# A change to a kernel

A Trainium2 kernel in raw Bass. Each change is traced through the code before it is run; then its result is given, and at the end why.

## The inputs

From the reference program:

~~~python
kernel_name = 'mk_vit_tower_d1_tok_img256_03ee64'
~~~

The reference program's inputs, by name, type and shape:

~~~text
x: float32 [4, 256, 56, 56]
L0_tok_w1: float32 [768, 256]
L0_tok_b1: float32 [768]
L0_tok_w2: float32 [256, 256]
L0_tok_b2: float32 [256]
L0_tok_pos_emb: float32 [7, 7]
L0_attn_qkv_w: float32 [256, 768]
L0_attn_qkv_b: float32 [768]
L0_attn_proj_w: float32 [256, 256]
L0_attn_proj_b: float32 [256]
L0_attn_rpb_table: float32 [127, 8]
L0_ffn_attention_mask: float32 [8, 1, 1, 4096]
L0_ffn_wr: float32 [256, 1]
L0_ffn_br: float32 [1]
L0_ffn_w1: float32 [256, 1024]
L0_ffn_b1: float32 [1024]
L0_ffn_w2: float32 [1024, 256]
L0_ffn_b2: float32 [256]
~~~

## The kernel

This version passes the check below. Parts that the changes do not touch are left out, as marked.

~~~python
from contextlib import ExitStack
import concourse.bass as bass
from concourse import mybir
ALU = mybir.AluOpType
# ... lines 5 to 10 stand in the diff
CT = C // 128
SIDE = 56
N = SIDE * SIDE
NH = 8
DH = C // NH
WS = 4
GROUP = SIDE // 2 * WS
UNIT = 2 * GROUP
UNITS = B * N // UNIT
HALFROW = SIDE // 2
CH = 448
CHUNKS = B * N // CH
PER_IMAGE = N // CH
QT = 112
NQ = CH // QT
G = 2
HG = NH // G
FIRST = 64
KT = 1 + (N - FIRST) // 128
SLOTS = 5
STACK = 3 * DH
HID = 4 * C
HT = HID // 128
KEEP = max(1, N // 2) - 1
# ... lines 35 to 37 left out
def view(dram, offset, dims):
    return bass.AP(dram.tensor, offset, dims)
ONE = 1
def start_counts(nc, sems, more=None):
    with nc.Block() as block:
        @block.vector
        def _(dve):
            for s in sems:
                dve.sem_inc(s, ONE)
            for s, uses in (more or {}).items():
                dve.sem_inc(s, uses)
def setup_tables(nc, d):
    with ExitStack() as ctx:
        sb = lambda n, s, t=F32: ctx.enter_context(nc.sbuf_tensor(n, s, t))
        sem = lambda n: ctx.enter_context(nc.semaphore(n))
# ... lines 53 to 63 left out
        def table(v, offset, dims):
# ... lines 65 to 125 left out
def window_attention(nc, d):
    with ExitStack() as ctx:
        sb = lambda n, s, t=F32: ctx.enter_context(nc.sbuf_tensor(n, s, t))
        ps = lambda n, s: ctx.enter_context(nc.psum_tensor(n, s, F32))
        sems = []
        def sem(name):
            sems.append(ctx.enter_context(nc.semaphore(name)))
            return sems[-1]
# ... lines 134 to 136 left out
        ident = sb("ident", [128, 128])
        ones = sb("ones", [GROUP, DH])
        tab = sb("tab", [GROUP, 2, CT, GROUP])
        tab_odd = sb("tab_odd", [GROUP, 2, CT, GROUP])
        xT = [sb(f"xT{i}", [128, CT, UNIT]) for i in range(2)]
# ... lines 142 to 153 left out
        consts_in, id_zero, id_set, ones_set, odd_in = (
            sem("consts_in"), sem("id_zero"), sem("id_set"), sem("ones_set"), sem("odd_in"))
# ... lines 156 to 168 left out
        def _(sp):
            sp.dma_start(w[:, :, :], d.w_tok.rearrange("(t p) n -> p t n", p=128)).then_inc(consts_in, 16)
            sp.dma_start(bias_col[:, :], d.b_tok[0:2 * C].rearrange("(t p) -> p t", p=128),
                         allow_slow_non_contiguous=True).then_inc(consts_in, 16)
# ... lines 173 to 183 left out
            def store(m, u):
                sp.wait_ge(normalized, ONE + 4 * m + 2 * u + 2)
                sp.dma_start(d.a1[2 * m + u], oT[u][:, :, :]).then_inc(o_out[u], 16)
            def load(m, u):
                sp.wait_ge(qkv_ready, ONE + JOBS * (2 * m + u + 1))
                sp.dma_start(xT[u][:, :, :], d.x[2 * m + u + 2]).then_inc(x_in[u], 16)
# ... lines 190 to 255 left out
            def turn(n, half):
                k = 2 * n + half
                pe.wait_ge(prob_ready, ONE + k + 1)
                pe.wait_ge(o_kept, ONE + k)
                for h in range(NH):
                    mm = nc.tensor.transpose(ps_t[0:GROUP, h // 4, (h % 4) * GROUP:(h % 4 + 1) * GROUP],
                                             prob[half][:, h, :], ident[0:GROUP, 0:GROUP])
                mm.then_inc(t_ready, 1)
# ... lines 264 to 395 left out
        sb = lambda n, s, t=F32: ctx.enter_context(nc.sbuf_tensor(n, s, t))
        ps = lambda n, s: ctx.enter_context(nc.psum_tensor(n, s, F32))
        sems = []
        def sem(name):
            sems.append(ctx.enter_context(nc.semaphore(name)))
            return sems[-1]
# ... lines 402 to 406 left out
        ident = sb("ident2", [128, 128])
# ... lines 408 to 415 left out
        xn = sb("xn", [QT, NQ, C])
        xnT = sb("xnT", [128, CT, CH])
        full = [sb(f"full{i}", [128, CH]) for i in range(2)]
        hi = [sb(f"hi{i}", [128, CH], F32R) for i in range(2)]
        lo = [sb(f"lo{i}", [128, CH], F32R) for i in range(2)]
        v = sb("v_rows", [QT, NQ, C])
        ps_h = ps("ps_h", [128, 2, 512])
        ps_x = ps("ps_x", [128, 2, 512])
        ps_q = ps("ps_q2", [128, 2, 512])
        ps_v = ps("ps_v", [128, 2, 512])
        consts_in, id_zero, id_set, half_set = sem("consts_in2"), sem("id_zero2"), sem("id_set2"), sem("half_set")
        a_in = [sem(f"a_in{i}") for i in range(2)]
        h_ready, h_kept, h_out = sem("h_ready"), sem("h_kept"), sem("h_out")
        stats_ready, mv_ready, veps_ready, rstd_ready, xn_ready = (
            sem("stats_ready"), sem("mv_ready"), sem("veps_ready"), sem("rstd_ready"), sem("xn_ready"))
        xT_ready, xT_kept, q_ready, full_ready, hi_ready, lo_ready, parts_out = (
            sem("xT_ready"), sem("xT_kept"), sem("q_ready"), sem("full_ready"), sem("hi_ready"), sem("lo_ready"),
            [sem(f"parts_out{i}") for i in range(2)])
# ... lines 434 to 447 left out
            def load(m, i):
                for u in range(2):
                    sp.dma_start(aT[i][:, u, :, :], d.a1[2 * m + u]).then_inc(a_in[i], 16)
# ... lines 451 to 501 left out
            def hidden(m, i):
                pe.wait_ge(a_in[i], ONE + 16 * (m - i) + 32)
                pe.wait_ge(h_kept, ONE + 2 * m)
                for r in range(NQ):
                    for c in range(CT):
                        mm = nc.tensor.matmul(ps_h[0:QT, r // 2, (r % 2) * C:(r % 2 + 1) * C],
                                              aT[i][:, r // 2, c, (r % 2) * QT:(r % 2 + 1) * QT], w_out[:, c, :],
                                              start=(c == 0), stop=(c == CT - 1))
                    if r % 2:
                        mm.then_inc(h_ready, 1)
            def turn(m):
                pe.wait_ge(xn_ready, ONE + NQ * (m + 1))
                pe.wait_ge(xT_kept, ONE + CT * m)
                for c in range(CT):
                    for r in range(NQ):
                        mm = nc.tensor.transpose(ps_x[:, c, r * QT:(r + 1) * QT], xn[:, r, c * 128:(c + 1) * 128],
                                                 ident[0:QT, 0:QT])
                    mm.then_inc(xT_ready, 1)
# ... lines 520 to 616 left out
BLK = 128
# ... lines 618 to 620 left out
TILE_BLOCK = [7 * s // 2 for s in range(PER_IMAGE)]
# ... lines 622 to 633 left out
        at = entries.index(e)
# ... lines 635 to 643 left out
    slots = [[(e, 0) for e in range(a, z)] for a, z in zip(begins, ends)]
    slots[-1] += [(e, 1) for e in range(SPILLS[-1])]
    return entries, slots
def full_attention(nc, d):
    with ExitStack() as ctx:
        sb = lambda n, s, t=F32: ctx.enter_context(nc.sbuf_tensor(n, s, t))
        ps = lambda n, s: ctx.enter_context(nc.psum_tensor(n, s, F32))
        sems = []
        def sem(name):
            sems.append(ctx.enter_context(nc.semaphore(name)))
            return sems[-1]
# ... lines 655 to 661 left out
        ident = sb("ident3", [128, 128])
        ident_r = sb("ident_r", [128, 128], F32R)
        ones = sb("ones3", [128, 2, DH])
# ... lines 665 to 678 left out
        id_zero, id_set, idr_set, ones_set, rows_set, tops_set = (
            sem("id_zero3"), sem("id_set3"), sem("idr_set"), sem("ones_set3"), sem("rows_set"), sem("tops_set"))
# ... lines 681 to 685 left out
        o_kept, den_kept, recip_done, out_ready = sem("o_kept3"), sem("den_kept"), sem("recip_done"), sem("out_ready")
        out_out = [sem(f"out_out{u}") for u in range(2)]
        HALVES = PER_IMAGE * PHASES
        TILES = HG * KT
# ... lines 690 to 695 left out
        entries, slots = max_entries()
# ... lines 697 to 715 left out
        FIRST_ROUND = 0
# ... lines 717 to 782 left out
            def store(x):
                sp.wait_ge(out_ready, ONE + x.h + 1)
                sp.dma_start(d.a2[G * PER_IMAGE * x.b + G * x.s + x.g], out[x.v][:, :]).then_inc(out_out[x.v], 16)
# ... lines 786 to 866 left out
        def _(pe):
# ... lines 868 to 885 left out
            def weigh(x, t):
# ... lines 887 to 891 left out
                for j in range(HG):
                    mm = nc.tensor.matmul(ps_o[j * DH:(j + 1) * DH, 0:CH], values[x.u][:, t, j * DH:(j + 1) * DH],
                                          prob[:, t % SLOTS, j, :], start=(t == 0), stop=(t == KT - 1))
                mm.then_inc(tile_used, 1)
            def total(x, k):
                if k == 0:
                    pe.wait_ge(den_kept, ONE + x.h)
                else:
                    pe.wait_ge(summed, ONE + x.h * ADDS_HALF + sum(ADDS[:k]))
                for j in range(HG):
                    moving = prob[:, 0, j, :] if k == 0 else tile_sum[(k - 1) % 2][:, j, :]
                    mm = nc.tensor.matmul(ps_d[j * DH:(j + 1) * DH, 0:CH], ones[:, int(k > 0), :], moving,
                                          start=(k == 0), stop=(k == SUMS))
                mm.then_inc(d_used, 1)
            def fill(y, e, next_phase):
# ... lines 907 to 910 left out
                if kind == "turn":
                    pair, = what
                    pe.wait_ge(shift_ready, ONE + 2 * PER_IMAGE * p + 2 * group + pair + 1)
                    base = TILE_BLOCK[group]
# ... lines 915 to 929 left out
                at = 4 * BLK if ahead else BLK * (r - TILE_BLOCK[group])
                rows = min(BLK, N - BLK * r)
# ... lines 932 to 935 left out
                mm = nc.tensor.matmul(o[:, 0:CH], tile[0:STACK, j, at:at + rows], keys[u][0:STACK, j, c * CH:(c + 1) * CH],
                                      start=True, stop=not corner, skip_group_check=corner)
                if corner:
                    mm = nc.tensor.matmul(o[:, CH - BLK:CH], corner_hi[:, j, :], ident_r[:, :],
# ... lines 940 to 953 left out
            def half(x):
                y = after(x)
                slot = [(e, n) for e, n in slots[y.s] if not (n and last_phase(y))] if x.has_next else []
                done = 0
# ... lines 958 to 983 left out
        def _(act):
# ... lines 985 to 988 left out
            def half(x):
                for t in range(KT):
                    at, k = keys_of(t)
# ... lines 992 to 1008 left out
        def _(dve):
            def take(y, e, next_phase):
# ... lines 1011 to 1020 left out
                rows = min(BLK, N - BLK * r)
# ... lines 1022 to 1041 left out
            def half(x):
                y = after(x)
                slot = [(e, n) for e, n in slots[y.s] if not (n and last_phase(y))] if x.has_next else []
                pieces = [scores * len(slot) // TILES for scores in RECIP_SCORES]
                for at in range(len(slot) + 1):
# ... lines 1047 to 1051 left out
                    if at < len(slot):
                        take(y, *slot[at])
            nc.vector.memset(tops[:, :, :, :], 0.0).then_inc(tops_set, 1)
            nc.vector.memset(shift[:, :, :, :], 0.0).then_inc(tops_set, 1)
            nc.vector.memset(ones[0:FIRST, 0, :], 1.0).then_inc(ones_set, 1)
            nc.vector.memset(ones[FIRST:128, 0, :], 0.0).then_inc(ones_set, 1)
            for u in range(2):
                nc.vector.memset(values[u][FIRST:128, 0, :], 0.0).then_inc(ones_set, 1)
            nc.vector.memset(prob[FIRST:128, 0, :, :], 0.0).then_inc(ones_set, 1)
            dve.wait_ge(tops_set, ONE + 2)
            for e in range(slots[0][-1][0] + 1):
                take(Half(FIRST_ROUND, 0), e, 0)
            halves(dve, half)
            end = HALVES - 1
# ... lines 1066 to 1079 stand in the diff
        sems = []
        def sem(name):
            sems.append(ctx.enter_context(nc.semaphore(name)))
            return sems[-1]
        w = sb("w_proj", [128, CT, C])
# ... lines 1085 to 1091 stand in the diff
        h1b = sb("h1_biased", [QT, NQ, C])
        h2 = [sb(f"h2{i}", [QT, NQ, C]) for i in range(2)]
        stats = sb("stats4", [QT, NQ, 6])
# ... lines 1095 to 1097 left out
        rstd = sb("rstd4", [QT, NQ])
        xn = [sb(f"xn4{i}", [QT, NQ, C]) for i in range(2)]
        base = [sb(f"base{i}", [QT, NQ, C]) for i in range(2)]
# ... lines 1101 to 1116 stand in the diff
            sp.dma_start(w[:, :, :], d.w_proj.rearrange("(t p) n -> p t n", p=128)).then_inc(consts_in, 16)
            sp.dma_start(bias[:, :, :], view(d.b_proj, 0, [[0, QT], [0, NQ], [1, C]])).then_inc(consts_in, 16)
            sp.dma_start(w_gate[:, :], view(d.w_gate, 0, [[0, QT], [1, C]])).then_inc(consts_in, 16)
            sp.dma_start(b_gate[:, :], view(d.b_gate, 0, [[0, QT], [1, 1]])).then_inc(consts_in, 16)
            def load(m, i):
                for g in range(G):
                    sp.dma_start(aT[i][:, g, :], d.a2[2 * m + g]).then_inc(a_in[i], 16)
# ... lines 1124 to 1130 stand in the diff
                for i in range(2):
                    m = 2 * m2 + i
                    sp.wait_ge(biased, ONE + m + 1)
                    sp.wait_ge(h_ready, ONE + 2 * m + 2)
                    load(m + 2, i)
                    store(m, i)
            store(CHUNKS - 2, 0)
# ... lines 1138 to 1154 stand in the diff
            def add_bias(m, i):
                pool.wait_ge(a_in[i], ONE + 24 * (m - i) + 48)
                pool.wait_ge(h_kept, ONE + 2 * m)
                nc.gpsimd.tensor_tensor(h1b[:, :, :], h1[i][:, :, :], bias[:, :, :], ALU.add).then_inc(biased, 1)
# ... lines 1159 to 1161 left out
            def add_base(m, i):
                pool.wait_ge(xn_ready, ONE + NQ * (m + 1))
                pool.wait_ge(base_out[i], ONE + 8 * (m - i))
                nc.gpsimd.tensor_tensor(base[i][:, :, :], h2[i][:, :, :], xn[i][:, :, :], ALU.add).then_inc(base_ready, 1)
            add_bias(0, 0)
            with pool.Fori(0, CHUNKS // 2 - 1) as m2:
                for i in range(2):
                    m = 2 * m2 + i
# ... lines 1170 to 1175 left out
            root(CHUNKS - 1)
            add_base(CHUNKS - 1, 1)
# ... lines 1178 to 1223 stand in the diff
                                            h1b[:, 2 * a:2 * a + 2, :].rearrange("p r c -> p (r c)"),
                                            ALU.add).then_inc(h_kept, 1)
                dve.wait_ge(h_kept, ONE + 2 * m + 2)
# ... lines 1227 to 1229 left out
                nc.vector.tensor_tensor(both[:, :, :], stats[:, :, 1:3], stats[:, :, 4:6], ALU.add).then_inc(mv_ready, 1)
                nc.vector.tensor_tensor(apart[:, :], stats[:, :, 1], stats[:, :, 4], ALU.subtract).then_inc(mv_ready, 1)
                dve.wait_ge(mv_ready, ONE + 5 * m + 2)
                nc.vector.tensor_scalar(mean[:, :], both[:, :, 0], 0.5, None, ALU.mult).then_inc(mv_ready, 1)
                nc.vector.tensor_scalar(within[:, :], both[:, :, 1], 1.0 / C, EPS, ALU.mult,
                                        ALU.add).then_inc(mv_ready, 1)
                nc.vector.scalar_tensor_tensor(out=between[:, :], in0=apart[:, :], scalar=0.25, in1=apart[:, :],
                                               op0=ALU.mult, op1=ALU.mult).then_inc(mv_ready, 1)
# ... lines 1238 to 1244 stand in the diff
                for r in range(NQ):
                    dve.wait_ge(xn_ready, ONE + NQ * m + r + 1)
                    nc.vector.tensor_tensor_reduce(product[:, r, :], xn[i][:, r, :], w_gate[:, :], 1.0, 0.0, ALU.mult,
                                                   ALU.add, dots[:, r:r + 1]).then_inc(dots_ready, 1)
                dve.wait_ge(dots_ready, ONE + NQ * (m + 1))
                nc.vector.tensor_scalar(gates, dots[:, :], b_gate[:, 0:1], None, ALU.add).then_inc(gate_ready, 1)
            flat = gate[:, :, :].rearrange("p b i -> p (b i)")
            with dve.Fori(0, CHUNKS // 2) as m2:
# ... lines 1253 to 1430 stand in the diff
    def scratch(name, shape, dt=F32):
        return nc.dram_tensor(name, shape, dt, kind="Internal").ap()
    d.win_bias = scratch("win_bias", [4, GROUP, GROUP])
    d.negs = scratch("negs", [28, 28])
    d.skew = scratch("skew", [NH * 128 * 257])
    d.corner = scratch("corner_parts", [G, 128, 2, HG, 128])
    d.a1 = scratch("window_out", [UNITS, 128, CT, UNIT])
    d.h1 = scratch("hidden1", [CHUNKS, QT, NQ, C])
    d.q = scratch("q_parts", [G, 2, 128, B * N])
    d.k = scratch("k_parts", [G, 2, 128, B * N])
# ... lines 1441 to 1448 stand in the diff
    full_attention(nc, d)
    gated_ffn(nc, d)
def kernel(**inputs):
# ... lines 1452 to 1455 left out
    def rolled(x, axis):
        k = WS // 2
        head, tail = np.split(x, [k], axis=axis)
        return np.concatenate([tail, head], axis=axis)
# ... lines 1460 to 1493 left out
~~~

## The check

Each version is built for the chip and then run in the instruction-level simulator with its race detector on. The run must end, and the outputs must be finite and agree with the reference within bounds. A version can fail by a data race, a semaphore race, a deadlock, NaN or inf, wrong values, a read of memory that it has not written, or a refusal by the build. The simulator fills memory that was never written with NaN and refuses most reads of bytes that still belong to an earlier tile.

## Change 1, to the kernel above

~~~diff
--- before.py
+++ after.py
@@ -5,6 +5,8 @@
 ACT = mybir.ActivationFunctionType
 AX = mybir.AxisListType
 F32 = mybir.dt.float32
+I32 = mybir.dt.int32
+U32 = mybir.dt.uint32
 F32R = mybir.dt.float32r
 B = 4
 C = 256
@@ -1066,14 +1068,22 @@
             keep_out(end, end % 2)
             for piece in range(RECIPS):
                 recip(end, piece)
+PAY = C + 2
+COEF, TOKEN = C, C + 1
+UT = 98
+UNIT_ROWS = NQ * UT
+FFN_UNITS = (KEEP + 1) // UNIT_ROWS
+TILES = N // QT
+DIGIT = 3
+STEPS = [max(0, 31 - DIGIT * (k + 1)) for k in range(-(-31 // DIGIT))]
 def gated_ffn(nc, d):
     with ExitStack() as outer:
         osb = lambda n, s, t=F32: outer.enter_context(nc.sbuf_tensor(n, s, t))
-        xnT = osb("xnT4", [128, CHUNKS, CT, CH])
-        gate = osb("gate", [QT, B, PER_IMAGE * NQ])
-        project_out(nc, d, xnT, gate)
-        ffn(nc, d, xnT, gate)
-def project_out(nc, d, xnT, gate):
+        pay = osb("pay", [QT, CHUNKS * NQ, PAY])
+        gate = osb("gate", [QT, B, TILES])
+        project_out(nc, d, pay, gate)
+        ffn(nc, d, pay, gate)
+def project_out(nc, d, pay, gate):
     with ExitStack() as ctx:
         sb = lambda n, s, t=F32: ctx.enter_context(nc.sbuf_tensor(n, s, t))
         ps = lambda n, s: ctx.enter_context(nc.psum_tensor(n, s, F32))
@@ -1085,7 +1095,6 @@
         bias = sb("bias_proj", [QT, NQ, C])
         w_gate = sb("w_gate", [QT, C])
         b_gate = sb("b_gate", [QT, 1])
-        ident = sb("ident4", [128, 128])
         minus_half = sb("minus_half4", [QT, NQ])
         aT = [sb(f"aT4{i}", [128, G, CH]) for i in range(2)]
         h1 = [sb(f"h1b{i}", [QT, NQ, C]) for i in range(2)]
@@ -1101,16 +1110,15 @@
         product = sb("product", [QT, NQ, C])
         dots = sb("dots", [QT, NQ])
         ps_h = ps("ps_h4", [128, 2, 512])
-        ps_x = ps("ps_x4", [128, 2, 512])
-        consts_in, id_zero, id_set, half_set = sem("consts_in4"), sem("id_zero4"), sem("id_set4"), sem("half_set4")
+        consts_in, half_set = sem("consts_in4"), sem("half_set4")
         a_in = [sem(f"a_in4{i}") for i in range(2)]
         biased, h_ready, h_kept = sem("biased"), sem("h_ready4"), sem("h_kept4")
         stats_ready, mv_ready, veps_ready, rstd_ready, xn_ready = (
             sem("stats_ready4"), sem("mv_ready4"), sem("veps_ready4"), sem("rstd_ready4"), sem("xn_ready4"))
-        xT_ready, xT_kept, base_ready = sem("xT_ready4"), sem("xT_kept4"), sem("base_ready")
+        base_ready, pay_kept = sem("base_ready"), sem("pay_kept")
         base_out = [sem(f"base_out{i}") for i in range(2)]
-        dots_ready, gate_ready, gate_out = sem("dots_ready"), sem("gate_ready"), sem("gate_out")
-        start_counts(nc, sems, {base_ready: 1, xT_ready: CT})
+        dots_ready, gate_ready = sem("dots_ready"), sem("gate_ready")
+        start_counts(nc, sems, {base_ready: 1, pay_kept: 1})
         block = ctx.enter_context(nc.Block())
         @block.sync
         def _(sp):
@@ -1124,7 +1132,7 @@
                 sp.dma_start(h1[i][:, :, :], d.h1[m]).then_inc(a_in[i], 16)
             def store(m, i):
                 sp.wait_ge(base_ready, ONE + m + 2)
-                sp.dma_start(d.base[m], base[i][:, :, :]).then_inc(base_out[i], 16)
+                sp.dma_start(d.out[m].rearrange("(i p) c -> p i c", p=QT), base[i][:, :, :]).then_inc(base_out[i], 16)
             load(0, 0)
             load(1, 1)
             with sp.Fori(0, CHUNKS // 2 - 1) as m2:
@@ -1138,17 +1146,8 @@
             store(CHUNKS - 1, 1)
             for i in range(2):
                 sp.wait_ge(base_out[i], ONE + 8 * CHUNKS)
-            sp.wait_ge(gate_ready, ONE + CHUNKS)
-            for b in range(B):
-                sp.dma_start(d.gate[b].rearrange("(i p) -> p i", p=QT), gate[:, b, :],
-                             allow_slow_non_contiguous=True).then_inc(gate_out, 16)
-            sp.wait_ge(gate_out, ONE + 16 * B)
         @block.gpsimd
         def _(pool):
-            nc.gpsimd.memset(ident[:, :], 0.0).then_inc(id_zero, 1)
-            pool.wait_ge(id_zero, ONE + 1)
-            nc.gpsimd.affine_select(out=ident[:, :], in_=ident[:, :], compare_op=ALU.not_equal, fill=1.0, base=0,
-                                    pattern=[[-1, 128]], channel_multiplier=1).then_inc(id_set, 1)
             nc.gpsimd.memset(minus_half[:, :], -0.5).then_inc(half_set, 1)
             pool.wait_ge(half_set, ONE + 1)
             pool.wait_ge(consts_in, ONE + 64)
@@ -1178,46 +1177,36 @@
         @block.tensor
         def _(pe):
             pe.wait_ge(consts_in, ONE + 64)
-            pe.wait_ge(id_set, ONE + 1)
-            def hidden(m, i):
+            def hidden(m, i, first=False):
                 pe.wait_ge(a_in[i], ONE + 24 * (m - i) + 48)
-                pe.wait_ge(h_kept, ONE + 2 * m)
                 for r in range(NQ):
+                    if r % 2 == 0 and not first:
+                        pe.wait_ge(h_kept, ONE + 2 * m - 1 + r // 2)
                     for c in range(CT):
                         mm = nc.tensor.matmul(ps_h[0:QT, r // 2, (r % 2) * C:(r % 2 + 1) * C],
                                               aT[i][:, c, r * QT:(r + 1) * QT], w[:, c, :],
                                               start=(c == 0), stop=(c == CT - 1))
                     if r % 2:
                         mm.then_inc(h_ready, 1)
-            def turn(m, i):
-                pe.wait_ge(xn_ready, ONE + NQ * (m + 1))
-                pe.wait_ge(xT_kept, ONE + CT * m)
-                for c in range(CT):
-                    for r in range(NQ):
-                        mm = nc.tensor.transpose(ps_x[:, c, r * QT:(r + 1) * QT], xn[i][:, r, c * 128:(c + 1) * 128],
-                                                 ident[0:QT, 0:QT])
-                    mm.then_inc(xT_ready, 1)
-            hidden(0, 0)
-            with pe.Fori(0, CHUNKS // 2 - 1) as m2:
-                hidden(2 * m2 + 1, 1)
-                turn(2 * m2, 0)
-                hidden(2 * m2 + 2, 0)
-                turn(2 * m2 + 1, 1)
-            hidden(CHUNKS - 1, 1)
-            turn(CHUNKS - 2, 0)
-            turn(CHUNKS - 1, 1)
+            hidden(0, 0, True)
+            hidden(1, 1)
+            with pe.Fori(1, CHUNKS // 2) as m2:
+                for i in range(2):
+                    hidden(2 * m2 + i, i)
         @block.scalar
         def _(act):
-            with act.Fori(0, CHUNKS) as m:
-                for c in range(CT):
-                    act.wait_ge(xT_ready, ONE + CT * (m + 1) + c + 1)
-                    nc.scalar.activation(xnT[:, m, c, :], ps_x[:, c, 0:CH], ACT.Copy).then_inc(xT_kept, 1)
+            with act.Fori(0, CHUNKS // 2) as m2:
+                for i in range(2):
+                    m = 2 * m2 + i
+                    act.wait_ge(xn_ready, ONE + NQ * (m + 1))
+                    nc.scalar.activation(pay[:, bass.ds(m * NQ, NQ), 0:C], xn[i][:, :, :], ACT.Copy).then_inc(pay_kept, 1)
         @block.vector
         def _(dve):
             dve.wait_ge(consts_in, ONE + 64)
             def norm(m, i, gates):
                 dve.wait_ge(biased, ONE + m + 1)
                 dve.wait_ge(base_ready, ONE + m)
+                dve.wait_ge(pay_kept, ONE + m)
                 for a in range(2):
                     dve.wait_ge(h_ready, ONE + 2 * m + a + 1)
                     nc.vector.tensor_tensor(h2[i][:, 2 * a:2 * a + 2, :].rearrange("p r c -> p (r c)"), ps_h[0:QT, a, :],
@@ -1238,7 +1227,6 @@
                 dve.wait_ge(mv_ready, ONE + 5 * (m + 1))
                 nc.vector.tensor_tensor(veps[:, :], within[:, :], between[:, :], ALU.add).then_inc(veps_ready, 1)
                 dve.wait_ge(rstd_ready, ONE + m + 1)
-                dve.wait_ge(xT_ready, ONE + CT * m)
                 for r in range(NQ):
                     nc.vector.tensor_scalar(xn[i][:, r, :], h2[i][:, r, :], mean[:, r:r + 1], rstd[:, r:r + 1],
                                             ALU.subtract, ALU.mult).then_inc(xn_ready, 1)
@@ -1253,178 +1241,309 @@
                 for i in range(2):
                     m = 2 * m2 + i
                     norm(m, i, flat[:, bass.ds(m * NQ, NQ)])
-def ffn(nc, d, xnT, gate):
+def ffn(nc, d, pay, gate):
     with ExitStack() as ctx:
         sb = lambda n, s, t=F32: ctx.enter_context(nc.sbuf_tensor(n, s, t))
         ps = lambda n, s: ctx.enter_context(nc.psum_tensor(n, s, F32))
-        sems = []
-        def sem(name):
-            sems.append(ctx.enter_context(nc.semaphore(name)))
-            return sems[-1]
-        TILES = N // QT
+        sem = lambda n: ctx.enter_context(nc.semaphore(n))
+        UNITS5 = B * FFN_UNITS
+        TALLY_STEP, FIRST_TRIAL, STEP_OPS = 3, 8, 6
+        SEARCH_STEP = FIRST_TRIAL + 3
+        SPARE_STEP = FIRST_TRIAL + STEP_OPS * len(STEPS) + 3
+        EQUAL_STEP, CHOSEN_STEP, LAST_STEP = SPARE_STEP + 1, SPARE_STEP + 6, SPARE_STEP + 16
+        WAYS = 1 << DIGIT
+        COLS = B * TILES
         w_up = sb("w_up", [128, CT, HID])
         w_down = sb("w_down", [128, HT, C])
         b_up = sb("b_up", [128, HT])
-        b_down = sb("b_down", [QT, C])
-        row = [sb(f"gate_row{i}", [QT, N]) for i in range(2)]
-        own = sb("own", [QT, TILES])
-        hits = sb("hits", [QT, 2, N], mybir.dt.bfloat16)
-        ties = sb("ties", [QT, 2, QT], mybir.dt.bfloat16)
-        count = sb("count", [QT, TILES, 4])
-        rank = sb("rank", [QT, TILES])
-        kept = sb("kept", [QT, TILES])
+        b_down = sb("b_down", [UT, 2, C])
+        ident = sb("ident5", [128, 128])
+        ones = sb("ones5", [QT, QT])
         earlier = sb("earlier", [QT, QT])
-        base = [sb(f"base5{i}", [QT, NQ, C]) for i in range(3)]
-        coefs = [sb(f"coefs{i}", [QT, TILES]) for i in range(2)]
-        hT = sb("hT", [128, HT, CH])
-        y = sb("y", [QT, NQ, C])
-        out = sb("out5", [QT, NQ, C])
+        tiles_before = sb("tiles_before", [COLS, B, TILES])
+        place = sb("place", [QT, B, TILES], I32)
+        digits = sb("digits", [QT, WAYS], I32)
+        table = sb("table", [QT, len(STEPS), WAYS], I32)
+        positive = sb("positive", [QT, COLS])
+        tally = sb("tally", [QT, B])
+        sign = sb("sign", [QT, B])
+        wanted = sb("wanted", [QT, B])
+        sized = sb("sized", [QT, B, TILES])
+        trial = sb("trial", [QT, B, WAYS], I32)
+        reached = sb("reached", [QT, B, WAYS, TILES])
+        counts = sb("counts", [QT, B, WAYS])
+        passed = sb("passed", [QT, B, WAYS])
+        found = sb("found", [QT, B, WAYS])
+        level = sb("level", [QT, B])
+        limit = sb("limit", [QT, B])
+        above = sb("above", [QT, B, TILES])
+        equal = sb("equal", [QT, B, TILES])
+        spare = sb("spare", [QT, B])
+        totals = [sb(f"totals{k}", [COLS, QT]) for k in range(2)]
+        fits = sb("fits", [QT, B, TILES])
+        chosen = sb("chosen", [QT, B, TILES])
+        local = sb("local", [QT, B, TILES])
+        left = sb("left", [QT, B, TILES])
+        moved = sb("moved", [QT, B, TILES])
+        slot = sb("slot", [QT, B, TILES])
+        slot_rows = sb("slot_rows", [QT, COLS], U32)
+        xs = [sb(f"xs{i}", [UT, NQ, PAY]) for i in range(3)]
+        xT = [sb(f"xT5{i}", [128, CT, UNIT_ROWS]) for i in range(2)]
+        hT = [sb(f"hT{i}", [128, HT, UNIT_ROWS]) for i in range(2)]
+        y = sb("y", [UT, NQ, C])
+        out = [sb(f"out5{i}", [UT, NQ, C]) for i in range(2)]
+        ps_x = ps("ps_x5", [128, 2, 512])
         ps_h = ps("ps_h5", [128, 4, 512])
-        ps_y = ps("ps_y", [128, 4, 512])
-        base_in = [sem(f"base_in{i}") for i in range(3)]
-        row_in = [sem(f"row_in{i}") for i in range(2)]
-        consts_in, h_ready, h_kept = sem("consts_in5"), sem("h_ready5"), sem("h_kept5")
-        y_ready, y_kept, out_ready, out_out = sem("y_ready"), sem("y_kept"), sem("out_ready5"), sem("out_out5")
-        tri_one, tri_set, zero_set = sem("tri_one"), sem("tri_set"), sem("zero_set5")
-        own_ready, counted, ranked, kept_ready, coefs_ready = (
-            sem("own_ready"), sem("counted"), sem("ranked"), sem("kept_ready"), sem("coefs_ready"))
-        start_counts(nc, sems)
+        ps_y = ps("ps_y", [128, 2, 512])
+        consts_in = sem("consts_in5")
+        id_zero, id_set, ones_set, tri_one, tri_set, span_one, span_cut, span_set, place_set, digits_set, tokens_set = (
+            sem("id_zero5"), sem("id_set5"), sem("ones_set5"), sem("tri_one"), sem("tri_set"), sem("span_one"),
+            sem("span_cut"), sem("span_set"), sem("place_set"), sem("digits_set"), sem("tokens_set"))
+        step, counted = sem("step"), sem("counted")
+        slots_ready = sem("slots_ready")
+        rows_in_slots = [sem(f"rows_in_slots{b}") for b in range(B)]
+        xs_in = [sem(f"xs_in{i}") for i in range(3)]
+        x_ready, x_kept, h_ready, h_kept, y_ready, y_kept, out_ready = (
+            sem("x_ready"), sem("x_kept"), sem("h_ready5"), sem("h_kept5"), sem("y_ready"), sem("y_kept"),
+            sem("out_ready5"))
+        out_out = [sem(f"out_out5{i}") for i in range(2)]
         block = ctx.enter_context(nc.Block())
-        OPS = 4 * TILES - 2
-        BUFFER = [j % 2 for j in range(PER_IMAGE - 1)] + [2]
-        USES = [BUFFER.count(i) for i in range(3)]
+        flat = "p b i -> p (b i)"
         @block.sync
         def _(sp):
-            sp.dma_start(row[0][:, :], view(d.gate, 0, [[0, QT], [1, N]])).then_inc(row_in[0], 16)
             sp.dma_start(w_up[:, :, :], d.w_up.rearrange("(t p) n -> p t n", p=128)).then_inc(consts_in, 16)
             sp.dma_start(w_down[:, :, :], d.w_down.rearrange("(t p) n -> p t n", p=128)).then_inc(consts_in, 16)
             sp.dma_start(b_up[:, :], d.b_up.rearrange("(t p) -> p t", p=128),
                          allow_slow_non_contiguous=True).then_inc(consts_in, 16)
-            sp.dma_start(b_down[:, :], view(d.b_down, 0, [[0, QT], [1, C]])).then_inc(consts_in, 16)
-            sp.dma_start(row[1][:, :], view(d.gate, N, [[0, QT], [1, N]])).then_inc(row_in[1], 16)
-            def load(m, i):
-                sp.dma_start(base[i][:, :, :], d.base[m]).then_inc(base_in[i], 16)
-            def store(m):
-                sp.wait_ge(out_ready, ONE + NQ * (m + 1))
-                sp.dma_start(d.out[m].rearrange("(i p) c -> p i c", p=QT), out[:, :, :]).then_inc(out_out, 16)
-            def image(b, last=False):
-                for j in range(PER_IMAGE):
-                    after = [k for k in range(j + 1, j + 1 + PER_IMAGE) if BUFFER[k % PER_IMAGE] == BUFFER[j]][0]
-                    store(PER_IMAGE * b + j)
-                    if after < PER_IMAGE or not last:
-                        load(PER_IMAGE * b + after, BUFFER[j])
-            for j, i in [(0, 0), (1, 1), (PER_IMAGE - 1, 2)]:
-                load(j, i)
-            for b in range(B):
-                if 2 <= b + 1 < B:
-                    sp.wait_ge(counted, ONE + OPS * b)
-                    sp.dma_start(row[(b + 1) % 2][:, :], view(d.gate, (b + 1) * N, [[0, QT], [1, N]])
-                                 ).then_inc(row_in[(b + 1) % 2], 16)
-                image(b, b == B - 1)
-            sp.wait_ge(out_out, ONE + 16 * CHUNKS)
+            sp.dma_start(b_down[:, :, :], view(d.b_down, 0, [[0, UT], [0, 2], [1, C]])).then_inc(consts_in, 16)
+            for u in range(UNITS5):
+                b, k = divmod(u, FFN_UNITS)
+                if k == 0:
+                    sp.wait_ge(rows_in_slots[b], 16 * TILES)
+                if u >= 3:
+                    sp.wait_ge(out_out[(u - 3) % 2], 16 * NQ * ((u - 3) // 2 + 1))
+                rows = d.slots[b * N + k * UNIT_ROWS:b * N + (k + 1) * UNIT_ROWS]
+                sp.dma_start(xs[u % 3][:, :, :], rows.rearrange("(r p) c -> p r c", p=UT)).then_inc(xs_in[u % 3], 16)
+            for i in range(2):
+                sp.wait_ge(out_out[i], 16 * NQ * (UNITS5 // 2))
         @block.gpsimd
         def _(pool):
+            nc.gpsimd.iota(digits[:, :], pattern=[[1, WAYS]], base=0, channel_multiplier=0).then_inc(digits_set, 1)
+            nc.gpsimd.memset(ones[:, :], 1.0).then_inc(ones_set, 1)
+            nc.gpsimd.iota(place[:, :, :], pattern=[[0, B], [QT, TILES]], base=0, channel_multiplier=1).then_inc(place_set, 1)
             nc.gpsimd.memset(earlier[:, :], 1.0).then_inc(tri_one, 1)
-            pool.wait_ge(tri_one, ONE + 1)
+            pool.wait_ge(tri_one, 1)
             nc.gpsimd.affine_select(out=earlier[:, :], in_=earlier[:, :], compare_op=ALU.is_gt, fill=0.0, base=0,
-                                    pattern=[[-1, QT]], channel_multiplier=1).then_inc(tri_set, 1)
+                                    pattern=[[1, QT]], channel_multiplier=-1).then_inc(tri_set, 1)
+            nc.gpsimd.memset(tiles_before[:, :, :], 1.0).then_inc(span_one, 1)
+            pool.wait_ge(span_one, 1)
+            nc.gpsimd.affine_select(out=tiles_before[:, :, :], in_=tiles_before[:, :, :], compare_op=ALU.is_ge, fill=0.0,
+                                    base=0, pattern=[[-TILES, B], [0, TILES]], channel_multiplier=1).then_inc(span_cut, 1)
+            pool.wait_ge(span_cut, 1)
+            nc.gpsimd.affine_select(out=tiles_before[:, :, :], in_=tiles_before[:, :, :], compare_op=ALU.is_gt, fill=0.0,
+                                    base=0, pattern=[[TILES, B], [1, TILES]], channel_multiplier=-1).then_inc(span_set, 1)
+            nc.gpsimd.iota(pay[:, :, TOKEN].bitcast(I32), pattern=[[QT, COLS]], base=0, channel_multiplier=1
+                           ).then_inc(tokens_set, 1)
+            nc.gpsimd.memset(ident[:, :], 0.0).then_inc(id_zero, 1)
+            pool.wait_ge(id_zero, 1)
+            nc.gpsimd.affine_select(out=ident[:, :], in_=ident[:, :], compare_op=ALU.not_equal, fill=1.0, base=0,
+                                    pattern=[[-1, 128]], channel_multiplier=1).then_inc(id_set, 1)
+            def scatter(b, i):
+                col = b * TILES + i
+                nc.gpsimd.indirect_dma_start(d.slots, bass.IndirectOffsetOnAxis(ap=slot_rows[:, col:col + 1], axis=0),
+                                             pay[:, col, :], None).then_inc(rows_in_slots[b], 16)
+            def add_rows(u):
+                pool.wait_ge(out_ready, NQ * (u + 1))
+                for r in range(NQ):
+                    nc.gpsimd.indirect_dma_start(
+                        d.out_rows, bass.IndirectOffsetOnAxis(ap=xs[u % 3][:, r, TOKEN:TOKEN + 1].bitcast(U32), axis=0),
+                        out[u % 2][:, r, :], None, compute_op=ALU.add).then_inc(out_out[u % 2], 16)
+            pool.wait_ge(tokens_set, 1)
+            pool.wait_ge(slots_ready, 2)
+            for i in range(TILES):
+                scatter(0, i)
+            for b in range(B):
+                for k in range(FFN_UNITS):
+                    if b + 1 < B:
+                        for i in range(k * TILES // FFN_UNITS, (k + 1) * TILES // FFN_UNITS):
+                            scatter(b + 1, i)
+                    u = b * FFN_UNITS + k
+                    if u > 0:
+                        add_rows(u - 1)
+            add_rows(UNITS5 - 1)
         @block.tensor
         def _(pe):
-            pe.wait_ge(consts_in, ONE + 64)
-            def up(m, t):
-                if t < 4:
-                    pe.wait_ge(h_kept, ONE + HT * m)
-                else:
-                    pe.wait_ge(h_kept, ONE + HT * m + t - 3)
+            pe.wait_ge(ones_set, 1)
+            def total(k, what):
+                nc.tensor.matmul(ps_y[0:QT, 0, 0:what.shape[-1]], ones[:, :], what, start=True, stop=True
+                                 ).then_inc(counted, 1)
+            pe.wait_ge(step, TALLY_STEP)
+            total(0, tally[:, :])
+            for k in range(len(STEPS)):
+                pe.wait_ge(step, SEARCH_STEP + STEP_OPS * k)
+                total(k, counts[:, :, :].rearrange("p b w -> p (b w)"))
+            pe.wait_ge(step, SPARE_STEP)
+            total(0, tally[:, :])
+            pe.wait_ge(tri_set, 1)
+            pe.wait_ge(span_set, 1)
+            for k, (mask, at) in enumerate(((equal, EQUAL_STEP), (chosen, CHOSEN_STEP))):
+                pe.wait_ge(step, at)
+                nc.tensor.matmul(ps_h[0:COLS, k, 0:QT], mask[:, :, :].rearrange(flat), ones[:, :],
+                                 start=True, stop=True).then_inc(counted, 1)
+                pe.wait_ge(step, at + 1)
+                nc.tensor.matmul(ps_h[0:QT, 2 + k, 0:COLS], earlier[:, :], mask[:, :, :].rearrange(flat),
+                                 start=True, stop=False)
+                nc.tensor.matmul(ps_h[0:QT, 2 + k, 0:COLS], totals[k][:, :], tiles_before[:, :, :].rearrange(flat),
+                                 start=False, stop=True).then_inc(counted, 1)
+            pe.wait_ge(step, LAST_STEP)
+            pe.wait_ge(id_set, 1)
+            pe.wait_ge(consts_in, 64)
+            def turn(u):
+                pe.wait_ge(xs_in[u % 3], 16 * (u // 3 + 1))
+                if u > 0:
+                    pe.wait_ge(x_kept, CT * u)
                 for c in range(CT):
-                    mm = nc.tensor.matmul(ps_h[:, t % 4, 0:CH], w_up[:, c, t * 128:(t + 1) * 128], xnT[:, m, c, :],
-                                          start=(c == 0), stop=(c == CT - 1))
-                mm.then_inc(h_ready, 1)
-            def down(m, r):
-                pe.wait_ge(h_kept, ONE + HT * (m + 1))
-                pe.wait_ge(y_kept, ONE + NQ * m)
+                    for r in range(NQ):
+                        mm = nc.tensor.transpose(ps_x[:, c, r * UT:(r + 1) * UT], xs[u % 3][:, r, c * 128:(c + 1) * 128],
+                                                 ident[0:UT, 0:UT])
+                    mm.then_inc(x_ready, 1)
+            def up(u):
+                pe.wait_ge(x_kept, CT * (u + 1))
                 for t in range(HT):
-                    mm = nc.tensor.matmul(ps_y[0:QT, r, 0:C], hT[:, t, r * QT:(r + 1) * QT], w_down[:, t, :],
-                                          start=(t == 0), stop=(t == HT - 1))
-                mm.then_inc(y_ready, 1)
-            with pe.Fori(0, CHUNKS) as m:
-                for t in range(HT):
-                    up(m, t)
+                    if HT * u + t >= 4:
+                        pe.wait_ge(h_kept, HT * u + t - 3)
+                    for c in range(CT):
+                        mm = nc.tensor.matmul(ps_h[:, t % 4, 0:UNIT_ROWS], w_up[:, c, t * 128:(t + 1) * 128],
+                                              xT[u % 2][:, c, :], start=(c == 0), stop=(c == CT - 1))
+                    mm.then_inc(h_ready, 1)
+            def down(u):
+                pe.wait_ge(h_kept, HT * (u + 1))
                 for r in range(NQ):
-                    down(m, r)
+                    if u > 0 and r % 2 == 0:
+                        pe.wait_ge(y_kept, 2 * (u - 1) + r // 2 + 1)
+                    for t in range(HT):
+                        mm = nc.tensor.matmul(ps_y[0:UT, r // 2, (r % 2) * C:(r % 2 + 1) * C],
+                                              hT[u % 2][:, t, r * UT:(r + 1) * UT], w_down[:, t, :],
+                                              start=(t == 0), stop=(t == HT - 1))
+                    if r % 2:
+                        mm.then_inc(y_ready, 1)
+            turn(0)
+            up(0)
+            turn(1)
+            for u in range(UNITS5):
+                if u + 1 < UNITS5:
+                    up(u + 1)
+                if u + 2 < UNITS5:
+                    turn(u + 2)
+                down(u)
         @block.scalar
         def _(act):
-            act.wait_ge(consts_in, ONE + 64)
-            with act.Fori(0, CHUNKS) as m:
-                act.wait_ge(y_ready, ONE + NQ * m)
+            act.wait_ge(consts_in, 64)
+            def keep_x(u):
+                if u > 1:
+                    act.wait_ge(h_ready, HT * (u - 1))
+                for c in range(CT):
+                    act.wait_ge(x_ready, CT * u + c + 1)
+                    nc.scalar.activation(xT[u % 2][:, c, :], ps_x[:, c, 0:UNIT_ROWS], ACT.Copy).then_inc(x_kept, 1)
+            def gelu(u):
+                if u > 1:
+                    act.wait_ge(y_ready, 2 * (u - 1))
                 for t in range(HT):
-                    act.wait_ge(h_ready, ONE + HT * m + t + 1)
-                    nc.scalar.activation(hT[:, t, :], ps_h[:, t % 4, 0:CH], ACT.Gelu_apprx_tanh,
+                    act.wait_ge(h_ready, HT * u + t + 1)
+                    nc.scalar.activation(hT[u % 2][:, t, :], ps_h[:, t % 4, 0:UNIT_ROWS], ACT.Gelu_apprx_tanh,
                                          bias=b_up[:, t:t + 1]).then_inc(h_kept, 1)
+            keep_x(0)
+            gelu(0)
+            keep_x(1)
+            for u in range(UNITS5):
+                if u + 1 < UNITS5:
+                    gelu(u + 1)
+                if u + 2 < UNITS5:
+                    keep_x(u + 2)
         @block.vector
         def _(dve):
-            def take_own(b):
-                nc.vector.tensor_copy(own[:, :], gate[:, b, :]).then_inc(own_ready, 1)
-                dve.wait_ge(own_ready, ONE + b + 1)
-                dve.wait_ge(row_in[b % 2], ONE + 16 * (b // 2 + 1))
-            def compare(b, i):
-                a, z = i * QT, (i + 1) * QT
-                mine = own[:, i:i + 1]
-                gates = row[b % 2]
-                def tally(lo, hi, op, slot):
-                    nc.vector.tensor_scalar(hits[:, i % 2, lo:hi], gates[:, lo:hi], mine, 0.0, op, ALU.add,
-                                            accum_out=count[:, i, slot:slot + 1]).then_inc(counted, 1)
-                if i > 1:
-                    dve.wait_ge(counted, ONE + OPS * b + 4 * (i - 1) - 1)
-                elif b > 0:
-                    dve.wait_ge(ranked, ONE + b)
-                if i > 0:
-                    tally(0, a, ALU.is_ge, 0)
-                if i < TILES - 1:
-                    tally(z, N, ALU.is_gt, 1)
-                tally(a, z, ALU.is_gt, 2)
-                nc.vector.scalar_tensor_tensor(out=ties[:, i % 2, :], in0=gates[:, a:z], scalar=mine,
-                                               in1=earlier[:, :], op0=ALU.is_equal, op1=ALU.mult,
-                                               accum_out=count[:, i, 3:4]).then_inc(counted, 1)
-            def settle(b):
-                dve.wait_ge(counted, ONE + OPS * (b + 1))
-                nc.vector.tensor_reduce(rank[:, :], count[:, :, :], AX.X, ALU.add).then_inc(ranked, 1)
-                dve.wait_ge(ranked, ONE + b + 1)
-                nc.vector.tensor_scalar(kept[:, :], rank[:, :], float(KEEP), None, ALU.is_lt).then_inc(kept_ready, 1)
-                dve.wait_ge(kept_ready, ONE + b + 1)
-                nc.vector.tensor_tensor(coefs[b % 2][:, :], own[:, :], kept[:, :], ALU.mult).then_inc(coefs_ready, 1)
-                dve.wait_ge(coefs_ready, ONE + b + 1)
-            def finish(b, j):
-                m, i = PER_IMAGE * b + j, BUFFER[j]
-                dve.wait_ge(base_in[i], ONE + 16 * (USES[i] * b + BUFFER[:j + 1].count(i)))
-                dve.wait_ge(out_out, ONE + 16 * m)
+            done = [0]
+            def then(ins):
+                done[0] += 1
+                ins.then_inc(step, 1)
+                dve.wait_ge(step, done[0])
+            def per_tile(x):
+                return x[:, :].unsqueeze(2).broadcast_to([QT, B, TILES])
+            dve.wait_ge(digits_set, 1)
+            for k, low in enumerate(STEPS):
+                ins = nc.vector.tensor_scalar(table[:, k, :], digits[:, :], low, None, ALU.logical_shift_left)
+            then(ins)
+            then(nc.vector.tensor_scalar(positive[:, :], gate[:, :, :].rearrange(flat), 0.0, None, ALU.is_ge))
+            then(nc.vector.tensor_reduce(tally[:, :], positive[:, :].rearrange("p (b i) -> p b i", b=B), AX.X, ALU.add))
+            assert done[0] == TALLY_STEP
+            dve.wait_ge(counted, 1)
+            then(nc.vector.tensor_scalar(sign[:, :], ps_y[0:QT, 0, 0:B], float(KEEP), None, ALU.is_ge))
+            then(nc.vector.tensor_scalar(wanted[:, :], sign[:, :], float(2 * KEEP - N - 1), float(N - KEEP + 1),
+                                         ALU.mult, ALU.add))
+            then(nc.vector.tensor_scalar(sign[:, :], sign[:, :], 2.0, -1.0, ALU.mult, ALU.add))
+            then(nc.vector.tensor_tensor(sized[:, :, :], gate[:, :, :], per_tile(sign), ALU.mult))
+            then(nc.vector.memset(level[:, :], 0.0))
+            for k in range(len(STEPS)):
+                then(nc.vector.tensor_tensor(trial[:, :, :], level[:, :].bitcast(I32).unsqueeze(2).broadcast_to([QT, B, WAYS]),
+                                             table[:, k, :].unsqueeze(1).broadcast_to([QT, B, WAYS]), ALU.bitwise_or))
+                then(nc.vector.tensor_tensor(reached[:, :, :, :],
+                                             sized[:, :, :].unsqueeze(2).broadcast_to([QT, B, WAYS, TILES]),
+                                             trial[:, :, :].bitcast(F32).unsqueeze(3).broadcast_to([QT, B, WAYS, TILES]),
+                                             ALU.is_ge))
+                then(nc.vector.tensor_reduce(counts[:, :, :], reached[:, :, :, :], AX.X, ALU.add))
+                assert done[0] == SEARCH_STEP + STEP_OPS * k
+                dve.wait_ge(counted, k + 2)
+                then(nc.vector.tensor_tensor(passed[:, :, :], ps_y[0:QT, 0, 0:B * WAYS].rearrange("p (b w) -> p b w", b=B),
+                                             wanted[:, :].unsqueeze(2).broadcast_to([QT, B, WAYS]), ALU.is_ge))
+                then(nc.vector.tensor_tensor(found[:, :, :], passed[:, :, :], trial[:, :, :].bitcast(F32), ALU.mult))
+                then(nc.vector.tensor_reduce(level[:, :], found[:, :, :], AX.X, ALU.max))
+            then(nc.vector.tensor_tensor(limit[:, :], level[:, :], sign[:, :], ALU.mult))
+            then(nc.vector.tensor_tensor(above[:, :, :], gate[:, :, :], per_tile(limit), ALU.is_gt))
+            then(nc.vector.tensor_reduce(tally[:, :], above[:, :, :], AX.X, ALU.add))
+            assert done[0] == SPARE_STEP
+            then(nc.vector.tensor_tensor(equal[:, :, :], gate[:, :, :], per_tile(limit), ALU.is_equal))
+            assert done[0] == EQUAL_STEP
+            dve.wait_ge(counted, len(STEPS) + 3)
+            then(nc.vector.tensor_copy(totals[0][:, :], ps_h[0:COLS, 0, 0:QT]))
+            then(nc.vector.tensor_scalar(spare[:, :], ps_y[0:QT, 0, 0:B], -1.0, float(KEEP), ALU.mult, ALU.add))
+            dve.wait_ge(counted, len(STEPS) + 4)
+            then(nc.vector.tensor_tensor(fits[:, :, :], ps_h[0:QT, 2, 0:COLS].rearrange("p (b i) -> p b i", b=B),
+                                         per_tile(spare), ALU.is_lt))
+            then(nc.vector.tensor_tensor(fits[:, :, :], fits[:, :, :], equal[:, :, :], ALU.mult))
+            then(nc.vector.tensor_tensor(chosen[:, :, :], fits[:, :, :], above[:, :, :], ALU.add))
+            assert done[0] == CHOSEN_STEP
+            dve.wait_ge(counted, len(STEPS) + 5)
+            then(nc.vector.tensor_copy(totals[1][:, :], ps_h[0:COLS, 1, 0:QT]))
+            then(nc.vector.tensor_tensor(pay[:, :, COEF], gate[:, :, :].rearrange(flat), chosen[:, :, :].rearrange(flat),
+                                         ALU.mult))
+            dve.wait_ge(place_set, 1)
+            then(nc.vector.tensor_copy(local[:, :, :], place[:, :, :]))
+            dve.wait_ge(counted, len(STEPS) + 6)
+            ranks = ps_h[0:QT, 3, 0:COLS].rearrange("p (b i) -> p b i", b=B)
+            then(nc.vector.tensor_tensor(left[:, :, :], local[:, :, :], ranks, ALU.subtract))
+            then(nc.vector.tensor_scalar(left[:, :, :], left[:, :, :], float(KEEP), None, ALU.add))
+            then(nc.vector.tensor_tensor(moved[:, :, :], ranks, left[:, :, :], ALU.subtract))
+            then(nc.vector.tensor_tensor(moved[:, :, :], moved[:, :, :], chosen[:, :, :], ALU.mult))
+            then(nc.vector.tensor_tensor(slot[:, :, :], left[:, :, :], moved[:, :, :], ALU.add))
+            for b in range(B):
+                ins = nc.vector.tensor_scalar(slot[:, b, :], slot[:, b, :], float(b * N), None, ALU.add)
+            then(ins)
+            assert done[0] == LAST_STEP - 1
+            nc.vector.tensor_copy(slot_rows[:, :], slot[:, :, :].rearrange(flat)).then_inc(slots_ready, 2)
+            then(nc.vector.memset(level[:, :], 0.0))
+            assert done[0] == LAST_STEP
+            dve.wait_ge(consts_in, 64)
+            for u in range(UNITS5):
+                if u > 1:
+                    dve.wait_ge(out_out[u % 2], 16 * NQ * (u // 2))
+                for a in range(2):
+                    dve.wait_ge(y_ready, 2 * u + a + 1)
+                    nc.vector.tensor_tensor(y[:, 2 * a:2 * a + 2, :].rearrange("p r c -> p (r c)"), ps_y[0:UT, a, :],
+                                            b_down[:, :, :].rearrange("p r c -> p (r c)"), ALU.add).then_inc(y_kept, 1)
                 for r in range(NQ):
-                    dve.wait_ge(y_ready, ONE + NQ * m + r + 1)
-                    nc.vector.tensor_tensor(y[:, r, :], ps_y[0:QT, r, 0:C], b_down[:, :], ALU.add).then_inc(y_kept, 1)
-                for r in range(NQ):
-                    dve.wait_ge(y_kept, ONE + NQ * m + r + 1)
-                    nc.vector.scalar_tensor_tensor(out=out[:, r, :], in0=y[:, r, :],
-                                                   scalar=coefs[b % 2][:, j * NQ + r:j * NQ + r + 1],
-                                                   in1=base[i][:, r, :], op0=ALU.mult, op1=ALU.add
-                                                   ).then_inc(out_ready, 1)
-            nc.vector.memset(count[:, :, :], 0.0).then_inc(zero_set, 1)
-            dve.wait_ge(zero_set, ONE + 1)
-            dve.wait_ge(tri_set, ONE + 1)
-            dve.wait_ge(consts_in, ONE + 64)
-            take_own(0)
-            for i in range(TILES):
-                compare(0, i)
-            settle(0)
-            for b in range(B):
-                if b + 1 < B:
-                    take_own(b + 1)
-                for j in range(PER_IMAGE):
-                    if b + 1 < B:
-                        for i in range(j * NQ, (j + 1) * NQ):
-                            compare(b + 1, i)
-                    finish(b, j)
-                if b + 1 < B:
-                    settle(b + 1)
+                    dve.wait_ge(y_kept, 2 * u + r // 2 + 1)
+                    nc.vector.tensor_scalar(out[u % 2][:, r, :], y[:, r, :], xs[u % 3][:, r, COEF:COEF + 1], None,
+                                            ALU.mult).then_inc(out_ready, 1)
 class Dram:
     pass
 def vit_tower(nc, d):
@@ -1441,8 +1560,8 @@
     d.v = scratch("v_rows_dram", [CHUNKS, CH, C])
     d.v_rows = d.v.rearrange("(b k) n c -> b (k n) c", b=B)
     d.a2 = scratch("attention_out", [G * CHUNKS, 128, CH])
-    d.base = scratch("base_rows", [CHUNKS, QT, NQ, C])
-    d.gate = scratch("gate_rows", [B, N])
+    d.slots = scratch("rows_by_slot", [B * N, PAY])
+    d.out_rows = d.out.rearrange("m n c -> (m n) c")
     setup_tables(nc, d)
     window_attention(nc, d)
     project_qkv(nc, d)
~~~

### Trace

1. The diff in order.
 - Header: `I32`, `U32` added. `xnT` [128, CHUNKS, CT, CH] is replaced by `pay` [112, 112, 258]; constants UT=98, UNIT_ROWS=392, FFN_UNITS, DIGIT, STEPS are added.
 - project_out: `ident`, `ps_x`, transposes, the gate store and the semaphores `xT_ready`, `xT_kept`, `gate_out` go. `pay_kept` comes in, primed by 1. The base store goes to `d.out`. `hidden` waits `h_kept` per bank. Scalar copies xn into `pay`.
 - ffn: rewritten as a threshold search, a slot scatter, dense units over kept rows, and an accumulating scatter into `d.out_rows`. Semaphores there now start at 0.
 - Dram: `d.base`, `d.gate` go; `d.slots`, `d.out_rows` are added.

2. Constants. N=3136, KEEP=1568-1=1567, KEEP+1=1568=4*392, so FFN_UNITS=4 and UNITS5=16. TILES=28, COLS=112, CHUNKS=28, NQ=4. STEPS: ceil(31/3)=11 entries, 28,25,...,1, then max(0,-2)=0. The last step has low=0 and overlaps bit 1 and bit 2 already set by low=1 (bits 1..3). The operation is bitwise_or, so the trial set repeats values and `max` picks the best; bit 0 is settled. The first step covers bits 28..30, and the digit 7<<28 gives 0x70000000, finite. Can a trial be NaN? After level 0x70000000, low=25 with digit 7 gives 0x7E000000, finite. If level reached 0x7F800000, NaN would appear; also trial 0x7F8 patterns need level 0x7E000000 to pass. With gates near unit size the level top digit is 3 (0x30000000) at most, and the trials then stay at 0x3E000000, 0x3FC00000 and so on. All finite; the product passed*trial is 0 or the trial.

3. `hidden` waits. h_kept carries two increments per chunk plus ONE. For m=1, r=0: ONE+1, the first bank of chunk 0 drained; r=2: ONE+2. For m, a: 2m-1+a = 2(m-1)+a+1, exactly the drain of that bank. On first, the bank is fresh. Two groups share one bank with `start` in different columns, and the first group is complete before the second begins, so clearing bits does no harm. The DVE reads bank 0 while PE writes bank 1: separate banks.

4. Does removing `turn` remove a guard? aT[i] reload: sp waits `h_ready` ONE+2m+2 and `biased`, still present. xn[i] rewrite at chunk m: DVE waits `pay_kept` ONE+m. The primer of 1 means m actual increments are ONE+1+m; waiting ONE+m gives m-1 copies done, so chunks up to m-2 are done and xn[i] from m-2 is free. h2[i] is released by `base_ready` the same way, primed. xn is also read by add_base (base_ready) and by tensor_tensor_reduce on DVE itself; the latter two chunks back has `dots_ready` waits. Closed.

5. Scalar copy: waits `xn_ready` ONE+NQ*(m+1), writes pay[:, m*4.., 0:256], 3-D on both sides. CHUNKS order m → tiles m*4+r, column b*28+i: matches `gate`, whose flat slice is m*NQ. Token p+112*col: row b*3136+i*112+p. Base store: row i*112+p of chunk m, same numbering. The last Fori trip has m=27, giving 108..111. Block ends join the engines before ffn begins; `sp` waits base_out to 8*CHUNKS = 16*14 = 224 each. Closed, so d.out is written before accumulation.

6. SBUF in ffn, bytes per partition: pay 112*258*4=115584; gate 448. w_up 2*1024*4=8192; w_down 8*256*4=8192; b_up 32; b_down 2048; ident 512; ones, earlier, tiles_before, place 448 each =1792; digits 32; table 352; positive 448; tally, sign, wanted 48; sized 448; trial 128; reached 4*8*28*4=3584; counts, passed, found 384; level, limit 32; above, equal 896; spare 16; totals 896; fits, chosen, local, left, moved, slot 2688; slot_rows 448; xs 3*4*258*4=12384; xT 2*2*392*4=6272; hT 2*8*392*4=25088; y 4096; out 8192. Sum: 116032 + 18976 (w_up through ident) + 1792 + 13248 (digits to slot_rows, rounded up) + 56032 ≈ 206080. The limit: about 208 KiB. About 6.9 KB of room by this sum. The middle recomputed: 32+352+448+48+448+128+3584+384+32+896+16+896+2688+448 = 10400, giving about 203230 in all, about 9.6 KB under. Setup constants elsewhere are in closed contexts as far as is printed. project_out: the old xnT was 28*2*448*4=100352, so it grows by 15232 minus ident; its other buffers are w 2048, bias 4096, aT 7168, h1 8192, h1b 4096, h2 8192, xn 8192, base 8192, product 4096 and small ones; far below. PSUM: ffn 2+4+2=8 banks.

7. Sign logic. sign=1 when at least KEEP gates are nonnegative. wanted = KEEP in that case: 2K-N-1+N-K+1=K. Otherwise N-K+1 for negated values: the K-th largest is the (N-K+1)-th smallest, so the (N-K+1)-th largest of -gate. Magnitude search counts sized >= trial; trial 0 always passes, since sized >= 0 count is at least wanted in the first case. In the second, negatives number more than N-K, hence at least N-K+1. Limit = level*sign is the K-th value. Negative zero compares equal. Spare = K - count above; fits: tied rank < spare. `earlier` keeps entries where column - partition > 0, so earlier[q,p]=1 for q<p; as lhsT it sums earlier partitions. tiles_before[c', c]: same image and c>c'. The first select keeps partition - 28b >= 0, the second 28b+i-partition > 0. Correct; totals[k][c, p] is each column's sum in every p, from mask.T @ ones. Rank order is tile-major then partition, so index order.

8. Step counters. 1 table, 2 positive, 3 tally = TALLY_STEP. Sign, wanted, sign, sized, level =8. Trial 9, reached 10, counts 11 = SEARCH_STEP. Six per step: 8+66=74, limit 75, above 76, tally 77 = 8+66+3. Equal 78. totals 79, spare 80, fits 81, fits 82, chosen 83 = SPARE+6. totals 84, COEF 85, local 86, left 87, left 88, moved 89, moved 90, slot 91, slot 92 =LAST-1 (93). Correct. counted: 1, then 11, then spare 13, equal total 14, prefix 15 — code waits len+3=14, len+4=15, 16, 17. Correct. PE waits at+1 =79 for totals[0]; 84 for totals[1].

9. PSUM hazards in the search. ps_y bank 0: the spare tally matmul is followed by DVE read at step 80, with no later PE write until down(0), after LAST_STEP. Each total(k) follows the read in `passed`, which precedes later steps. For ps_h, different k use different banks. The only PE writes overlapping DVE reads are in other banks. `tally` rewrite at 77 follows counted 1. Clean.

10. The table ops: eleven writes with only the last incrementing. Is the first read ordered? DVE completion is in order on a strict FIFO, and the last op's increment stands for the earlier ones; likewise the four `slot` adds. `slots_ready` 2 by a single op: one increment by 2; the wait is 2. slot_rows float to U32 is a converting copy of exact integers under 2^24. pay COEF is written at 85, before.

11. Operand legality. `logical_shift_left` on I32 with Python int `low`: raw bit mode, an int immediate; the Trainium skill says an immediate there is a raw 32-bit pattern. bitwise_or with broadcast 3-D operands is fine. `reached`: 4-D operands [112, 4, 8, 28], three free dims, two tensors with step 0; the tensor-tensor layout takes three 3-D patterns counted how? The Trainium skill names `s3s3d3_tt` as three 3-D patterns. Here partition plus three free dims. If the three count free dims, it fits; the partition is carried by the channel count. This fits.

12. Slots. Chosen: slot = rank among chosen. Unchosen: place - rank + KEEP. `place` iota has pattern [[0,B],[112,28]], channel 1: local row index. Unique, covers 0..N-1 per image. Units read rows 0..1567 of each image: the 1567 chosen plus slot 1567, the first unchosen, whose COEF is 0. Its contribution adds 0. Each unit's 392 tokens are unique.

13. Scatter and waits. rows_in_slots[b] at 16*28=448; image 1's scatters issue during units k. Cycle check: sp needs rows_in_slots[1] at u=4; pool issues scatter(1, 21..27) at k=3, before add_rows(2). add_rows(2) needs out_ready 12, from unit 2, loaded without later images. For u=4, sp also waits out_out[1] 32*... for unit 1: 16*4*1. Pool issues add_rows(1) at k=2. No cycle. PE `turn(u+2)` before down(u): turn(5) at u=3 needs xs_in, needing unit 2's out_out and scatter of image 1, both earlier than down(3)? The scatters for image 1 at k=3 come after add_rows(1) in the pool queue, which needs down(1). add_rows(2) needs down(2), and turn(5) follows down(2). Turn(4) at u=2 precedes down(2): it needs the scatters (k=3, after add_rows(1)) and add_rows(1); both need only down(1). Closed.

14. Could x_kept overrun? turn(u) waits CT*u: all previous copies. Scalar keep_x(u) waits h_ready HT*(u-1): up(u-2) done. gelu(u) waits y_ready 2(u-1): down(u-2) done. At u=0 order: PE up(1), turn(2), down(0); ACT gelu(1), keep_x(2) waits h_ready 8, fine. DVE `out[u%2]` waits 16*4*(u//2): for u=2, 64, unit 0 done. `y` rewrite follows the earlier readers in DVE queue order, each finishing in order; the FIFO covers a write after a read. `y_kept` waits are printed.

15. Concurrent accumulates. add_rows(u) for successive units and r: tokens are distinct across units and calls, so no bytes are shared. A race detector that saw whole-tensor ranges for indirect destinations might object; the earlier scatters into `d.slots` while sp reads image 0's rows likewise have runtime-disjoint rows. xs[u%3] reuse: sp waits out_out of u-3, whose offsets and COEF have been read. out_out[(u-3)%2] increments: two units of one parity, u and u+2, may both be in flight? DVE writes out for u+2 only after out_out 64*(u//2+1), so increments do not mix. rows_in_slots separate by image. sp at u waiting unit u-3 with count ((u-3)//2+1)*64 is sound.

16. Findings: none certain. The riskiest access is the indirect scatter into `d.slots` beside unit loads; `sp.wait_ge(rows_in_slots[b], 16 * TILES)` and disjoint slot ranges close it. A pass is forecast, with residual doubt about detector granularity on indirect DMAs.

Verdict before the run: it passes the check (chance of passing: 73 in 100).

### Result

The version failed with a data race.

~~~text
RaceCondition: Single-core race (core 0)
WRITE(y) without proper synchronization with prior op READ(y) which is DVE instruction #8517, but this WRITE is only synchronized with DVE instructions through #8516.
Prior Instruction I-49503 : DVE TensorScalarPtr wait:S[y_kept]>=27 out=[dt.float32@out51_set:[[1024, 98], [1, 256]]] in=[dt.float32@y_set:[[1024, 98], [1, 256]], dt.float32@xs1_set+256:[[1032, 98], [1, 1]]] op0=AluOpType.mult reverse0=False op1=AluOpType.bypass reverse1=False apply_transpose=False is_tensor_scalar_addr=False is_scalar_tensor_tensor=False is_tensor_tensor_scan=False negate_second_output=False  update:S[out_ready5]++1
Current Instruction I-49512 : DVE TensorTensor wait:S[y_ready]>=29 out=[dt.float32@y_set:[[1024, 98], [1, 512]]] in=[dt.float32@ps_y_set:[[1024, 98], [1, 512]], dt.float32@b_down_set:[[512, 98], [1, 512]]] op=AluOpType.add  update:S[y_kept]++1
~~~

## Trying a fix

Step 14 lets DVE queue order cover the rewrite of `y`; the message denies that. The prior READ waits `y_kept` 27 = 2*13+0+1 and uses `xs1` and `out51`: unit 13, `r` = 0. The WRITE waits `y_ready` 29 = 2*14+0+1: unit 14, `a` = 0. No line of the rewritten `ffn` waits for the four multiplies that read `y`. Up to unit 13 they are covered indirectly: `out_ready`, `add_rows(u - 1)`, `out_out`, the load of unit u+2, `turn(u + 2)`, `down(u)`, `y_ready`. Units 14 and 15 have no such turn; unit 14 is covered only through unit 12. The repair must order unit u-1's reads before unit u's first write. DVE waiting for its own `out_ready` at `NQ * u` does so for every unit without another buffer or semaphore.

~~~diff
--- before.py
+++ after.py
@@ -1537,4 +1537,6 @@
                 if u > 1:
                     dve.wait_ge(out_out[u % 2], 16 * NQ * (u // 2))
+                if u > 0:
+                    dve.wait_ge(out_ready, NQ * u)
                 for a in range(2):
                     dve.wait_ge(y_ready, 2 * u + a + 1)
~~~

`out_ready` starts at 0 and gains four per unit, so `NQ * u` counts exactly the multiplies of units 0 to u-1, including both tail units. All of them stand earlier in the DVE queue, so the wait adds no cycle, and memory is unchanged. Other buffers were already reused in the steady part without complaint. What remains is a fault hidden behind unit 14, or wrong values from the search, ranks or accumulating scatter, which the stopped run never compared. Chance of passing: 86 in 100.

The patched version passed the check.

The run confirms that the added wait removes the reported race and that no second fault appears under the check; it was not run on a chip. The patch cures the fault. At `a` = 0 it waits for all four multiplies although only two read that half. The try's "No line of the rewritten `ffn` waits for the four multiplies" is false: `add_rows` has `pool.wait_ge(out_ready, NQ * (u + 1))`; DVE has no such wait.

## Why change 1 failed

The deciding rule comes from the message: a DVE write over bytes that an earlier DVE instruction reads needs a wait that covers that read's completion, direct or through other engines, or an explicit drain.

Before the change, `dve.wait_ge(out_out, ONE + 16 * m)` gave that order for every chunk, since each store had waited for the chunk's four `out_ready` increments. For a chip, the Trainium skill's vector engine page measures stale values for a read after a write; this is a write after a read, and no run here shows harm from it.

The trace in hindsight. Step 14 went wrong. It says "`y` rewrite follows the earlier readers in DVE queue order, each finishing in order; the FIFO covers a write after a read". It took queue order as an ordering between two DVE instructions without looking for a semaphore. The printed code showed the gap: `y` is a single buffer while `out` has two, and the wait on `out_out[u % 2]` reaches back two units.

Step 13 traced `turn(4)` and `turn(5)`, part of the chain that orders earlier units, but did not run it to the last trips, where `if u + 2 < UNITS5` last holds at u=13.

Step 16 placed the riskiest access at the indirect scatter. The patched version keeps that scatter and passed. The step totals and `counted` waits in step 8 hold, as does the corrected space sum of about 203230 bytes in step 6.

To carry over. When a change gives one buffer two copies and lengthens its release wait, list every single-copy buffer that the old wait also released, `y` here, and find the wait, direct or through other engines, that now orders its reuse. Run that check through the last trips, where prefetch guards drop the waits that ordered it indirectly.
